# A change to a kernel

A Trainium2 kernel in raw Bass. Each change is traced through the code before it is run; then its result is given, and at the end why.

## The inputs

From the reference program:

~~~python
kernel_name = 'mk_gnn_resnorm_d1_gnn_r8_dae6a2'
_drawn_inputs = setup_inputs
def setup_inputs(seed: int=0):
    np.random.seed(seed)
    _w = jnp.asarray
    def _rec_inputs():
        import jax
        import jax.numpy as jnp
        _gk = jax.random.key(seed)
        x = -0.0005121 + 1.001 * jax.random.normal(jax.random.fold_in(_gk, 1), (6250, 64), jnp.float32)
        _s = jax.random.randint(jax.random.fold_in(_gk, 2), (100000,), 0, 6250, jnp.int32)
        _d = jax.random.randint(jax.random.fold_in(_gk, 3), (100000,), 0, 6250, jnp.int32)
        _loop = jnp.arange(6250, dtype=jnp.int32)
        src = jnp.concatenate([_s, _d, _loop])
        dst = jnp.concatenate([_d, _s, _loop])
        _o = jnp.argsort(dst, stable=True)
        src = src[_o]
        dst = dst[_o]
        return (x, src, dst)
    x, src, dst = _rec_inputs()
    def _L0_gnn_setup():
        import jax, jax.numpy as jnp
        import numpy as np
        N = 6250
        E = 100000
        IN_NF = 64
        HID = 128
        OUT_NF = 64
        L = 4
        EH = HID // 2
        C = 1.0
        def _w(k, shape):
            return jax.random.normal(k, shape, dtype=jnp.float32) / np.sqrt(shape[-2]).astype(np.float32)
        key = jax.random.key(seed)
        ks = jax.random.split(key, 10)
        h = jax.random.normal(ks[0], (N, IN_NF), dtype=jnp.float32)
        edges = jax.random.randint(ks[1], (2, E), 0, N, dtype=jnp.int32)
        return {'h': h, 'edges': edges, 'W_in': _w(ks[2], (IN_NF, HID)), 'b_in': jnp.zeros((HID,), jnp.float32), 'eW1': _w(ks[3], (L, 2 * HID, EH)), 'eb1': jnp.zeros((L, EH), jnp.float32), 'eW2': _w(ks[4], (L, EH, EH)), 'eb2': jnp.zeros((L, EH), jnp.float32), 'nW1': _w(ks[5], (L, HID + EH, HID)), 'nb1': jnp.zeros((L, HID), jnp.float32), 'nW2': _w(ks[6], (L, HID, HID)), 'nb2': jnp.zeros((L, HID), jnp.float32), 'W_out': _w(ks[7], (HID, OUT_NF)), 'b_out': jnp.zeros((OUT_NF,), jnp.float32)}
    _L0_gnn_all = _L0_gnn_setup()
    _L0_gnn_in = {k: v for k, v in _L0_gnn_all.items() if k in ('W_in', 'b_in', 'eW1', 'eb1', 'eW2', 'eb2', 'nW1', 'nb1', 'nW2', 'nb2', 'W_out', 'b_out')}
    del _L0_gnn_all
    return {'x': x, 'src': src, 'dst': dst, 'L0_gnn_W_in': _L0_gnn_in['W_in'], 'L0_gnn_b_in': _L0_gnn_in['b_in'], 'L0_gnn_eW1': _L0_gnn_in['eW1'], 'L0_gnn_eb1': _L0_gnn_in['eb1'], 'L0_gnn_eW2': _L0_gnn_in['eW2'], 'L0_gnn_eb2': _L0_gnn_in['eb2'], 'L0_gnn_nW1': _L0_gnn_in['nW1'], 'L0_gnn_nb1': _L0_gnn_in['nb1'], 'L0_gnn_nW2': _L0_gnn_in['nW2'], 'L0_gnn_nb2': _L0_gnn_in['nb2'], 'L0_gnn_W_out': _L0_gnn_in['W_out'], 'L0_gnn_b_out': _L0_gnn_in['b_out']}
def setup_inputs(seed=0):
    import zlib
    import numpy as np
    out = dict(_drawn_inputs(seed))
    spreads = {'L0_gnn_b_in': (0.0, 0.1),
     'L0_gnn_eb1': (0.0, 0.1),
     'L0_gnn_eb2': (0.0, 0.1),
     'L0_gnn_nb1': (0.0, 0.634),
     'L0_gnn_nb2': (0.0, 0.465),
     'L0_gnn_b_out': (0.0, 0.8)}
    factors = {}
    for name, (base, spread) in spreads.items():
        noise = np.random.default_rng([zlib.crc32(name.encode()), seed]).standard_normal(out[name].shape)
        drawn = base * np.exp(spread * noise) if base else spread * noise
        out[name] = jnp.asarray(drawn.astype(out[name].dtype))
    for name, factor in factors.items():
        out[name] = (out[name] * factor).astype(out[name].dtype)
    return out
~~~

## The kernel

This version passes the check below. Parts that the changes do not touch are left out, as marked.

~~~python
import concourse.bass as bass
from concourse import mybir
from contextlib import ExitStack
F32 = mybir.dt.float32
BF16 = mybir.dt.bfloat16
I32 = mybir.dt.int32
ALU = mybir.AluOpType
ACT = mybir.ActivationFunctionType
AX = mybir.AxisListType
DVE_ONLY = [mybir.EngineType.DVE]
ACT_ONLY = [mybir.EngineType.Activation]
P = 128
TPQ = 8
PPQ = TPQ // 2
DMA = 16
ROUND = 12582912.0
def done(n):
    return n + 1
def divisor(n, most, even_count=False):
    return max(d for d in range(1, most + 1) if n % d == 0 and not (even_count and (n // d) % 2))
def build_gnn(nc, x, src, dst, W_in, b_in, eW1, eb1, eW2, eb2, nW1, nb1, nW2, nb2, W_out, b_out, out):
    N, F = x.shape
    E = src.shape[0]
    H = W_in.shape[1]
    L, _, EH = eW1.shape
    assert H == P and EH * 2 == P and F == EH
    NT = divisor(N, P)
    NB = N // NT
    GT = divisor(NB, 5, even_count=True)
    NG = NB // GT
    NI = NB // 2
    NC = -(-E // P)
    CTAIL = E - (P - 1) * NC
    assert 0 < CTAIL <= NC and NC - CTAIL <= P
    SB = divisor(NC, 16, even_count=True)
    NBAT = NC // SB
    GPB = -(-SB // 2)
    CB = divisor(NC, P)
    MEAN = E / NB ** 2
    BT = -(-int((MEAN + MEAN ** 0.5) * NB) // P)
    BT += BT % 2
    C = BT * P // NB
    FASTT = NB * BT
    UNITS = [(u, min(TPQ, BT - u)) for u in range(0, BT, TPQ)]
    NU = len(UNITS)
    NQ = -(-((E + NB * (P - 1)) // P) // TPQ)
    NQ += NQ % 2
    T = NQ * TPQ
    TT = FASTT + 1 + T
    RBF, RBG = divisor(FASTT, P), divisor(T, P)
# ... lines 51 to 63 left out
    records = nc.dram_tensor("records", (P * TT, 2), I32).ap()
    cell_rows = nc.dram_tensor("cell_rows", (NC, P), F32).ap()
    dtile_rows = nc.dram_tensor("dtile_rows", (NC, P), BF16).ap()
    src_rows_d = nc.dram_tensor("src_rows_d", (FASTT, P), BF16).ap()
    dst_rows_d = nc.dram_tensor("dst_rows_d", (FASTT, P), BF16).ap()
    gen_rows_d = nc.dram_tensor("gen_rows_d", (T, P), BF16).ap()
    dst_table = nc.dram_tensor("dst_table", (N, EH), F32).ap()
    with ExitStack() as ctx:
        def sb(name, shape, dt, c=ctx):
            return c.enter_context(nc.sbuf_tensor(name, shape, dt))
        def sem(name, n=0):
            if n:
                return [ctx.enter_context(nc.semaphore(f"{name}{k}")) for k in range(n)]
            return ctx.enter_context(nc.semaphore(name))
# ... lines 78 to 106 left out
        g_dst = sb("g_dst", [P, T], I32)
        tile_bucket = sb("tile_bucket", [P, T], I32)
        trips = sb("trips", [P, 1], I32)
        with ExitStack() as early:
            tri = sb("tri", [P, P], F32, early)
            ones = sb("ones", [P, P], F32, early)
            before = sb("before", [P, 2, 2 * P], F32, early)
# ... lines 114 to 151 left out
            first = sb("first", [P, NB], F32, early)
            trips_i = sb("trips_i", [P, 2], I32, early)
            PADT = 512
# ... lines 155 to 166 left out
        agg = sb("agg", [P, NB, EH], F32)
# ... lines 168 to 178 left out
        idx_stage = sb("idx_stage", [P, 2, TPQ], I32)
        gath = sb("gath", [P, 2, TPQ * EH], F32)
        s1 = sb("s1", [P, 2, PPQ * P], F32)
        msg = sb("msg", [P, 2, TPQ, EH], F32)
        msg_r1 = sb("msg_r1", [P, 2, TPQ, EH], F32)
        msg3 = sb("msg3", [P, 2, TPQ, 3, EH], BF16)
        u_sb = sb("u_sb", [H, 2, NT], F32)
        stat = sb("stat", [P, 4, NB], F32)
        psum = ctx.enter_context(nc.psum_tensor("psum", [P, 8, 512], F32))
        def bank2(k):
            return psum[:, k:k + 2, :].rearrange("p b c -> p (b c)")
# ... lines 190 to 200 left out
        turn = sem("turn")
# ... lines 202 to 215 left out
        batch_done = sem("batch_done", 2)
        looked = sem("looked")
        grouped = sem("grouped")
        count_set = sem("count_set")
        look_read = sem("look_read")
        rk = sem("rk")
# ... lines 222 to 225 left out
        tile_step = sem("tile_step")
        weights, b2_step, b1_zero = sem("weights"), sem("b2_step"), sem("b1_zero")
        tab_ps, tab_sum, tab_hi, tab_r, tab_mid, tab_done = (sem(n) for n in
            ("tab_ps", "tab_sum", "tab_hi", "tab_r", "tab_mid", "tab_done"))
        table_out = sem("table_out", 2)
        ids_in, pick_ready, pick_t_ready = sem("ids_in", 2), sem("pick_ready", 2), sem("pick_t_ready", 2)
        rows_ready, pre_ready, s1_ready, z_ready = (sem(n, 2) for n in ("rows_ready", "pre_ready", "s1_ready", "z_ready"))
        hi_ready, msg3_ready, agg_ready = sem("hi_ready", 2), sem("msg3_ready", 2), sem("agg_ready", 2)
        msg_set = sem("msg_set")
        bucket_out = sem("bucket_out", 2)
        split_step = sem("split_step")
        g_ids_in, g_pick_ready, g_pick_t_ready = sem("g_ids_in", 2), sem("g_pick_ready", 2), sem("g_pick_t_ready", 2)
        g_rows_ready, g_idx_ready, gathered = sem("g_rows_ready", 2), sem("g_idx_ready", 2), sem("gathered", 2)
        g_pre_ready, g_s1_ready, g_z_ready = (sem(n, 2) for n in ("g_pre_ready", "g_s1_ready", "g_z_ready"))
        g_msg_ready, g_agg_ready, g_added = (sem(n, 2) for n in ("g_msg_ready", "g_agg_ready", "g_added"))
# ... lines 241 to 244 left out
        N_WEIGHTS = 11
        N_CONSTS = 7
        SU = NI * NU
        block = ctx.enter_context(nc.Block())
        def unit(i, n):
            return (i, n) if n >= 0 else (i - 1, n + 2 * NU)
        def over_units(eng, step, lag):
            for n in range(2 * NU):
                step(0, n, first=True)
            if NI > 1:
                with eng.Fori(1, NI) as i:
                    for n in range(2 * NU):
                        step(i, n)
            for n in range(lag):
                step(NI, n, last=True)
        @block.sync
        def _(sp):
            x_v = x.rearrange("(i p) f -> p i f", p=NT)
            sp.dma_start(x_sb[0:NT, :, :], x_v).then_inc(loaded, DMA)
            sp.dma_start(W_in_sb[:, :], W_in).then_inc(loaded, DMA)
            sp.dma_start(b_in_sb[:, :], b_in.rearrange("(h o) -> h o", o=1)).then_inc(loaded, DMA)
            sp.dma_start(W_out_sb[:, :], W_out).then_inc(loaded, DMA)
# ... lines 267 to 277 left out
            with sp.Fori(0, NBAT // 2) as j:
                for s in range(2):
                    at = bass.ds((2 * j + s) * SB, SB)
                    sp.wait_ge(batch_done[s], done(j))
                    sp.dma_start(cell_bc[:, s, :], cell_rows[at, :].rearrange("t p -> (t p)").partition_broadcast(P)).then_inc(bc_in[s], DMA)
                    sp.dma_start(dtile_bc[:, s, :], dtile_rows[at, :].rearrange("t p -> (t p)").partition_broadcast(NB)).then_inc(bc_in[s], DMA)
# ... lines 284 to 298 left out
            with sp.Fori(0, L) as l:
# ... lines 300 to 311 left out
                def ids(i, n, first=False, last=False):
                    b, (u, tiles) = n // NU, UNITS[n % NU]
                    s, cnt = n % 2, l * SU + i * NU + n // 2
                    sp.wait_ge(pick_ready[s], done(2 * cnt))
                    for k, d in enumerate((src_rows_d, dst_rows_d)):
                        sp.dma_start(ids_bc[:, s, k, 0:tiles * P],
                                     d[bass.ds((2 * i + b) * BT + u, tiles), :].rearrange("t p -> (t p)")
                                     .partition_broadcast(P)).then_inc(ids_in[s], DMA)
# ... lines 320 to 331 left out
                for s in range(2):
                    sp.wait_ge(pick_ready[s], done(2 * (l + 1) * SU))
                    sp.sem_inc(turn, 1)
                with sp.Fori(0, n_trips) as j:
                    for s in range(2):
                        it = l * n_trips + j
                        sp.wait_ge(g_pick_ready[s], done(it))
                        sp.dma_start(ids_bc[:, s, 0, :], gen_rows_d[bass.ds((2 * j + s) * TPQ, TPQ), :]
                                     .rearrange("t p -> (t p)").partition_broadcast(P)).then_inc(g_ids_in[s], DMA)
                for s in range(2):
                    sp.wait_ge(g_pick_ready[s], done((l + 1) * n_trips))
                    sp.sem_inc(turn, 1)
            sp.wait_ge(h_ready, (L + 1) * NB)
            sp.dma_start(x_fin[0:NT, :, :], x_v).then_inc(x_back, DMA)
            sp.wait_ge(o_ready, 1)
            sp.dma_start(out.rearrange("(i p) f -> p i f", p=NT), y[0:NT, :, :]).then_inc(stored, DMA)
            sp.wait_ge(stored, DMA)
        @block.gpsimd
        def _(pool):
            G = nc.gpsimd
            for to, pattern, b0, mult in ((lane, [[1, P]], 0, 0), (part, [[1, 1]], 0, 1), (tile_i, [[1, NB]], 0, 0),
                                          (col_no, [[1, NC]], P - NC, 0), (tile_no, [[1, T]], 0, 0)):
                G.iota(to[:, :], pattern, base=b0, channel_multiplier=mult,
                       allow_small_or_imprecise_dtypes=True).then_inc(consts, 1)
            G.memset(src_raw[:, :], N).then_inc(consts, 1)
            G.memset(dst_raw[:, :], 0).then_inc(consts, 1)
            G.memset(pads[:, :, 0], -1).then_inc(pad_set, 1)
            G.memset(pads[:, :, 1], 0).then_inc(pad_set, 1)
            pool.wait_ge(padded, DMA * -(-TT // PADT))
            with pool.Fori(0, NBAT // 2) as j:
                for s in range(2):
                    pool.wait_ge(staged[s], 3 * (j + 1))
                    pool.sem_inc(turn, 1)
                    for c in range(SB):
                        G.indirect_dma_start(
                            out=records, out_offset=bass.IndirectOffsetOnAxis(ap=pos_stage[:, s, c:c + 1], axis=0),
                            in_=rec_stage[:, s, c, :], in_offset=None).then_inc(scattered[s], DMA)
            pool.wait_ge(sorted_, 4)
            more = pool.value_load(trips[0:1, 0:1], min_val=1, max_val=NQ // 2 - 1)
            n_trips = more + 1
            with pool.Fori(0, L) as l:
                with pool.Fori(0, n_trips) as j:
                    for s in range(2):
                        pool.wait_ge(g_idx_ready[s], l * n_trips + j + 1)
                        pool.sem_inc(turn, 1)
                        for t in range(TPQ):
                            G.indirect_dma_start(
                                out=gath[:, s, t * EH:(t + 1) * EH], out_offset=None, in_=dst_table,
                                in_offset=bass.IndirectOffsetOnAxis(ap=idx_stage[:, s, t:t + 1], axis=0),
                            ).then_inc(gathered[s], DMA)
        @block.vector
        def _(v):
            V = nc.vector
            for s_ in (*pick_ready, *g_pick_ready, *g_added, *bucket_out, *batch_done, rk, tile_step, look_read, count_set, split_step):
                v.sem_inc(s_, done(0))
            n_seq = [0]
            def step(ins):
                n_seq[0] += 1
                ins.then_inc(seq, 1)
                v.wait_ge(seq, n_seq[0])
            def bc(ap, shape, *dims):
                for d in dims:
                    ap = ap.unsqueeze(d)
                return ap.to_broadcast(shape)
            v.wait_ge(consts, N_CONSTS)
            step(V.tensor_scalar(ident[:, :], lane[:, :], part[:, 0:1], None, ALU.is_equal))
            step(V.tensor_copy(ident_b[:, :], ident[:, :]))
            step(V.tensor_scalar(tri[:, :], lane[:, :], part[:, 0:1], None, ALU.is_gt))
            step(V.memset(ones[:, :], 1.0))
            step(V.memset(ones_b[:, :], 1.0))
# ... lines 402 to 410 left out
            def tile_of(to, f, tmp, size=NT):
                step(V.tensor_scalar(tmp, f, 1.0 / size, -(size - 1) / (2.0 * size), ALU.mult, ALU.add))
                step(V.tensor_scalar(to, tmp, ROUND, -ROUND, ALU.add, ALU.add))
# ... lines 414 to 428 left out
            def one_hots(s, at, sems):
                for oh, t in ((oh_dt, dtile), (oh_st, stile)):
                    V.tensor_tensor(oh[:, s, :, :], bc(tile_i[:, :], [P, SB, NB], 1),
                                    bc(t[:, at], [P, SB, NB], 2), ALU.is_equal).then_inc(sems[s], 1)
# ... lines 433 to 458 left out
            RK = GPB + 6
            def batch(j, s, first_time=False):
                n_rk = (2 * j + s) * RK
                at = bass.ds((2 * j + s) * SB, SB)
                one_hots(s, at, oh_ready)
                v.wait_ge(bc_in[s], 2 * DMA * (j + 1))
                V.tensor_scalar(oh_d[:, s, :], dtile_bc[:, s, :], part[0:NB, 0:1], None,
                                ALU.is_equal).then_inc(oh_ready[s], 1)
                for g in range(GPB):
                    c0 = 2 * g
                    k = min(2, SB - c0)
                    gs = (s * GPB + g) % 2
                    n = (2 * j + s) * GPB + g
                    v.wait_ge(grouped, n + 1)
                    v.wait_ge(count_set, done(n))
                    V.tensor_tensor(look[:, 1 - gs, 0, :], look[:, gs, 0, :], group_ps[gs], ALU.add).then_inc(count_set, 1)
                    for m in range(k):
                        V.scalar_tensor_tensor(eq[:, m, 0:(m + 1) * P], cell_bc[:, s, c0 * P:(c0 + m + 1) * P],
                                               cell[:, bass.ds((2 * j + s) * SB + c0 + m, 1)], before[:, m, 0:(m + 1) * P],
                                               ALU.is_equal, ALU.mult, accum_out=r_in[:, s, c0 + m:c0 + m + 1])
                    v.wait_ge(looked, n + 1)
                    V.tensor_tensor(prod[:, gs, 0:k, :, :],
                                    look_ps[:, gs, 0:k * 2 * NB].rearrange("p (c w i) -> p c w i", w=2, i=NB),
                                    bc(oh_st[:, s, c0:c0 + k, :], [P, k, 2, NB], 2), ALU.mult).then_inc(look_read, 1)
                    v.wait_ge(look_read, done(n + 1))
                    V.reduce_sum(r_cell[:, s, c0:c0 + k, :], prod[:, gs, 0:k, :, :], AX.X).then_inc(rk, 1)
                v.wait_ge(rk, done(n_rk + GPB))
                base_at = r_cell[:, s, 0:SB, 1]
                V.tensor_tensor(f_d[:, :], base[:, at], base_at, ALU.subtract)
                V.tensor_tensor(f_r[:, :], r_cell[:, s, 0:SB, 0], r_in[:, s, :], ALU.add).then_inc(rk, 1)
                v.wait_ge(rk, done(n_rk + GPB + 1))
                V.scalar_tensor_tensor(f_t[:, :], f_r[:, :], float(C), f_d[:, :], ALU.is_lt, ALU.mult)
                V.tensor_tensor(f_u[:, :], f_r[:, :], base_at, ALU.add).then_inc(rk, 1)
                v.wait_ge(rk, done(n_rk + GPB + 2))
                V.tensor_tensor(f_lin[:, :], f_t[:, :], f_u[:, :], ALU.add).then_inc(rk, 1)
                v.wait_ge(rk, done(n_rk + GPB + 3))
                V.tensor_scalar(f_lo[:, :], f_lin[:, :], P - 1, None, ALU.bitwise_and).then_inc(rk, 1)
                V.tensor_scalar(f_hi[:, :], f_lin[:, :], 7, None, ALU.logical_shift_right).then_inc(rk, 1)
                v.wait_ge(rk, done(n_rk + GPB + 5))
                if not first_time:
                    v.wait_ge(scattered[s], DMA * SB * j)
                V.scalar_tensor_tensor(pos_stage[:, s, :], f_lo[:, :], float(TT), f_hi[:, :],
                                       ALU.mult, ALU.add).then_inc(staged[s], 1)
                V.tensor_copy(f_d[:, 0:1], f_d[:, 0:1]).then_inc(rk, 1)
                v.wait_ge(rk, done(n_rk + RK))
                v.sem_inc(batch_done[s], 1)
# ... lines 505 to 513 left out
            def transposed(k, r, n):
                v.wait_ge(t_done, k)
                if k > 3:
                    v.wait_ge(t_out, DMA * (k - 3))
                V.tensor_copy(rows_t[0:r, 0:n * P], t_ps[0:r, 0:n * P]).then_inc(t_copied, 1)
# ... lines 519 to 535 left out
            with v.Fori(0, L) as l:
                v.wait_ge(weights, DMA * N_WEIGHTS * (l + 1))
                B2 = 8
                def b2(k, ins):
                    ins.then_inc(b2_step, 1)
                    v.wait_ge(b2_step, l * B2 + k)
# ... lines 542 to 549 left out
                for g in range(NG + 2):
# ... lines 551 to 558 left out
                    if 1 <= g <= NG:
# ... lines 560 to 563 left out
                        V.tensor_tensor(tab_r1[0:NT, s, :, :], tab_f[0:NT, s, :, :], table[0:NT, at, 0, :],
                                        ALU.subtract).then_inc(tab_r, 1)
                    if g >= 2:
                        s, n, at = g % 2, l * NG + g - 2, slice((g - 2) * GT, (g - 1) * GT)
                        v.wait_ge(tab_mid, n + 1)
                        V.tensor_tensor(table[0:NT, at, 2, :], tab_r1[0:NT, s, :, :], table[0:NT, at, 1, :],
                                        ALU.subtract).then_inc(tab_done, 1)
                def cells(i, n, first=False, last=False):
                    if not last:
                        b, (u, tiles) = n // NU, UNITS[n % NU]
                        s, cnt = n % 2, l * SU + i * NU + n // 2
                        v.wait_ge(ids_in[s], 2 * DMA * (cnt + 1))
                        v.wait_ge(pre_ready[s], done(cnt))
                        for k in range(2):
                            V.tensor_scalar(pick[:, s, k, 0:tiles * P], ids_bc[:, s, k, 0:tiles * P], part[:, 0:1], None,
                                            ALU.is_equal).then_inc(pick_ready[s], 1)
                    if not (first and n < 2) and not (last and n > 1):
                        i2, n2 = unit(i, n - 2)
                        tiles, s, cnt = UNITS[n2 % NU][1], n2 % 2, l * SU + i2 * NU + n2 // 2
                        m2 = 2 * (l * 2 * SU + i2 * 2 * NU + n2)
                        v.wait_ge(hi_ready[s], cnt + 1)
                        V.tensor_tensor(msg_r1[:, s, 0:tiles, :], msg[:, s, 0:tiles, :], msg3[:, s, 0:tiles, 0, :],
                                        ALU.subtract).then_inc(split_step, 1)
                        v.wait_ge(split_step, done(m2 + 1))
                        V.tensor_copy(msg3[:, s, 0:tiles, 1, :], msg_r1[:, s, 0:tiles, :]).then_inc(split_step, 1)
                    if not (first and n < 1) and not (last and n > 0):
                        i1, n1 = unit(i, n - 1)
                        b, (u, tiles) = n1 // NU, UNITS[n1 % NU]
                        s, cnt = n1 % 2, l * SU + i1 * NU + n1 // 2
                        v.wait_ge(agg_ready[s], done(cnt))
                        V.tensor_tensor(pick_t[:, s, 0:tiles, :], bc(lane[:, :], [P, tiles, P], 1),
                                        bc(recv[:, bass.ds((2 * i1 + b) * BT + u, tiles)], [P, tiles, P], 2),
                                        ALU.is_equal).then_inc(pick_t_ready[s], 1)
                    if not (first and n < 2) and not (last and n > 1):
                        i2, n2 = unit(i, n - 2)
                        tiles, s = UNITS[n2 % NU][1], n2 % 2
                        v.wait_ge(split_step, done(m2 + 2))
                        V.tensor_tensor(msg3[:, s, 0:tiles, 2, :], msg_r1[:, s, 0:tiles, :], msg3[:, s, 0:tiles, 1, :],
                                        ALU.subtract).then_inc(msg3_ready[s], 1)
                    if not (first and n < 3) and not (last and n > 2):
                        i3, n3 = unit(i, n - 3)
                        if n3 % NU == NU - 1:
                            b = n3 // NU
                            cnt3 = l * SU + i3 * NU + n3 // 2
                            v.wait_ge(agg_ready[n3 % 2], done(cnt3 + 1))
                            V.reduce_sum(agg[:, bass.ds(2 * i3 + b, 1), :].rearrange("p o e -> p (o e)"),
                                         agg_ps[:, b, 0:3 * EH].rearrange("p (k e) -> p e k", e=EH),
                                         AX.X).then_inc(bucket_out[b], 1)
                over_units(v, cells, 3)
                more = v.value_load(trips[0:1, 0:1], min_val=1, max_val=NQ // 2 - 1)
                n_trips = more + 1
                v.wait_ge(bucket_out[0], done((l + 1) * NI))
                v.wait_ge(bucket_out[1], done((l + 1) * NI))
                def prepare(q, it, s):
                    v.wait_ge(g_ids_in[s], DMA * (it + 1))
                    v.wait_ge(g_pre_ready[s], done(it))
                    V.tensor_scalar(pick[:, s, 0, :], ids_bc[:, s, 0, :], part[:, 0:1], None,
                                    ALU.is_equal).then_inc(g_pick_ready[s], 1)
                    v.wait_ge(g_agg_ready[s], done(it))
                    V.tensor_tensor(pick_g[:, s, :, :], bc(lane[:, :], [P, TPQ, P], 1),
                                    bc(g_recv[:, bass.ds(q * TPQ, TPQ)], [P, TPQ, P], 2),
                                    ALU.is_equal).then_inc(g_pick_t_ready[s], 1)
                def add(q, it, s):
                    _, bucket = nc.values_load_multi_w_load_instructions(
                        tile_bucket[0:1, bass.ds(q * TPQ, TPQ)], engines=DVE_ONLY, min_val=0, max_val=NB - 1,
                        skip_runtime_bounds_check_because="a count of buckets that end before is 0 to NB - 1")
                    v.wait_ge(g_agg_ready[s], done(it + 1))
                    for k in range(TPQ):
                        if k:
                            v.wait_ge(g_added[s], done(it * TPQ + k))
                        else:
                            v.wait_ge(g_added[1 - s], done((it + s) * TPQ))
                        where = agg[:, bass.ds(bucket[k], 1), :].rearrange("p o e -> p (o e)")
                        V.tensor_tensor(where, where, agg_ps[:, s, k * EH:(k + 1) * EH], ALU.add).then_inc(g_added[s], 1)
# ... lines 638 to 666 left out
            Y, SQ, ST = y[0:NT, :, :], sq[0:NT, :, :], stat[0:NT, :, :]
# ... lines 668 to 678 left out
        def _(act):
            A = nc.scalar
# ... lines 681 to 686 left out
            for g in range(NG):
# ... lines 688 to 694 left out
                A.activation(hT[:, g * GT * NT:(g + 1) * GT * NT].rearrange("h (i c) -> h i c", c=NT),
                             grp_ps[s][:, 0:GT * P].rearrange("h (i c) -> h i c", c=P)[:, :, 0:NT],
                             ACT.Identity, bias=b_in_sb[:, 0:1]).then_inc(h_ready, GT)
            def batch(j, s, first_time=False):
                if not first_time:
                    act.wait_ge(scattered[s], DMA * SB * j)
                at = bass.ds((2 * j + s) * SB, SB)
                A.copy(rec_stage[:, s, :, 0], src_raw[:, at]).then_inc(staged[s], 1)
                A.copy(rec_stage[:, s, :, 1], dst_raw[:, at]).then_inc(staged[s], 1)
            act.wait_ge(look_ready, 1)
            for s in range(2):
                batch(0, s, first_time=True)
            with act.Fori(1, NBAT // 2) as j:
                for s in range(2):
                    batch(j, s)
            act.wait_ge(sorted_, 4)
            with act.Fori(0, L) as l:
                for g in range(NG + 1):
                    if g < NG:
                        act.wait_ge(tab_sum, l * NG + g + 1)
                        A.copy(table[0:NT, g * GT:(g + 1) * GT, 0, :], tab_f[0:NT, g % 2, :, :]).then_inc(tab_hi, 1)
                    if g:
                        act.wait_ge(tab_r, l * NG + g)
                        A.copy(table[0:NT, (g - 1) * GT:g * GT, 1, :], tab_r1[0:NT, (g - 1) % 2, :, :]).then_inc(tab_mid, 1)
                act.wait_ge(tab_done, (l + 1) * NG)
                def bucket_rows(i, b):
                    A.copy(rows[0:NT, b, :, :], table[0:NT, bass.ds(2 * i + b, 1), :, 0:EH]
                           .rearrange("p o k e -> p (o k) e")).then_inc(rows_ready[b], 1)
                def cells(i, n, first=False, last=False):
                    if not last:
                        s, cnt = n % 2, l * SU + i * NU + n // 2
                        tiles = UNITS[n % NU][1]
                        act.wait_ge(pre_ready[s], done(cnt + 1))
                        act.wait_ge(z_ready[s], done(cnt))
                        A.activation(s1[:, s, 0:tiles // 2 * P], pre_ps[:, s, 0:tiles // 2 * P],
                                     ACT.Silu).then_inc(s1_ready[s], 1)
                        if n % NU == NU - 1:
                            bucket_rows(i + 1, n // NU)
                    if not (first and n < 1) and not (last and n > 0):
                        i1, n1 = unit(i, n - 1)
                        tiles, s, cnt = UNITS[n1 % NU][1], n1 % 2, l * SU + i1 * NU + n1 // 2
                        act.wait_ge(z_ready[s], done(cnt + 1))
                        act.wait_ge(agg_ready[s], done(cnt))
                        A.activation(msg[:, s, 0:tiles, :].rearrange("p t e -> p (t e)"), z_ps[:, s, 0:tiles * EH],
                                     ACT.Silu).then_inc(msg_set, 1)
                        m1 = l * 2 * SU + i1 * 2 * NU + n1
                        act.wait_ge(msg_set, m1 + 1)
                        A.copy(msg3[:, s, 0:tiles, 0, :], msg[:, s, 0:tiles, :]).then_inc(hi_ready[s], 1)
                for b in range(2):
                    bucket_rows(0, b)
                over_units(act, cells, 1)
                more = act.value_load(trips[0:1, 0:1], min_val=1, max_val=NQ // 2 - 1)
                n_trips = more + 1
                def stage_indices(q, it, s):
                    act.wait_ge(g_pre_ready[s], done(it))
                    A.copy(idx_stage[:, s, :], g_dst[:, bass.ds(q * TPQ, TPQ)]).then_inc(g_idx_ready[s], 1)
                def stage_rows(q, it, s):
                    _, bucket = nc.values_load_multi_w_load_instructions(
                        tile_bucket[0:1, bass.ds(q * TPQ, TPQ)], engines=ACT_ONLY, min_val=0, max_val=NB - 1,
                        skip_runtime_bounds_check_because="a count of buckets that end before is 0 to NB - 1")
                    for k in range(TPQ):
                        A.copy(rows_g[0:NT, s, k, :, :],
                               table[0:NT, bass.ds(bucket[k], 1), :, 0:EH].rearrange("p o k e -> p (o k) e"),
                               ).then_inc(g_rows_ready[s], 1)
                def silus(it, s, ahead=None):
                    act.wait_ge(g_pre_ready[s], done(it + 1))
                    act.wait_ge(g_z_ready[s], done(it))
                    A.activation(s1[:, s, :], pre_ps[:, s, :], ACT.Silu).then_inc(g_s1_ready[s], 1)
                    if ahead is not None:
                        stage_indices(ahead, it + 1, s)
                    act.wait_ge(g_z_ready[s], done(it + 1))
                    act.wait_ge(g_agg_ready[s], done(it))
                    A.activation(msg[:, s, :, :].rearrange("p t e -> p (t e)"), z_ps[:, s, :],
                                 ACT.Silu).then_inc(g_msg_ready[s], 1)
                    if ahead is not None:
                        stage_rows(ahead, it + 1, s)
                for s in range(2):
                    act.wait_ge(table_out[s], DMA * (NG // 2) * (l + 1))
                    stage_indices(s, l * n_trips, s)
                    stage_rows(s, l * n_trips, s)
                for s in range(2):
                    act.wait_ge(agg_ready[s], done((l + 1) * SU))
                with act.Fori(0, more) as j:
                    for s in range(2):
                        silus(l * n_trips + j, s, ahead=2 * j + 2 + s)
# ... lines 780 to 790 left out
        def _(pe):
            def mm(o, a, b, start=True, stop=True):
                return nc.tensor.matmul(o, a, b, start=start, stop=stop)
# ... lines 794 to 810 left out
            def transpose(k, a, r, n, i):
                pe.wait_ge(t_ready, k)
                if k > 1:
                    pe.wait_ge(t_copied, k - 1)
                for m in range(n):
                    last = mm(t_ps[0:r, m * P:(m + 1) * P], a[:, m * r:(m + 1) * r], i[:, :])
                last.then_inc(t_done, 1)
# ... lines 818 to 822 left out
            Z = zeros_b[:, 0:NB]
# ... lines 824 to 857 left out
            with pe.Fori(0, L) as l:
# ... lines 859 to 869 left out
                def before_silu(i, n):
                    b, (u, tiles) = n // NU, UNITS[n % NU]
                    s, cnt, half = n % 2, l * SU + i * NU + n // 2, tiles // 2 * P
                    pe.wait_ge(s1_ready[s], done(cnt))
                    pe.wait_ge(pick_ready[s], done(2 * (cnt + 1)))
                    pe.wait_ge(rows_ready[b], l * (NI + 1) + i + 1)
                    at = pieces(tiles, u)
                    ends = {h: max(k for k, p in enumerate(at) if p[0] == h) for h in range(2)
                            if any(p[0] == h for p in at)}
                    for k in range(3):
                        for h in range(2):
                            mm(pre_ps[h * EH:(h + 1) * EH, s, 0:half], rows[0:NT, b, k, :],
                               pick[0:NT, s, 0, h * half:(h + 1) * half], start=k == 0, stop=k == 2 and h not in ends)
                    for m, (h, c0, w, d) in enumerate(at):
                        for k in range(3):
                            last = mm(pre_ps[h * EH:(h + 1) * EH, s, c0:c0 + w], table[0:NT, d, k, EH:P],
                                      pick[0:NT, s, 1, h * half + c0:h * half + c0 + w],
                                      start=False, stop=k == 2 and m == ends[h])
                    last.then_inc(pre_ready[s], 1)
                def second(i, n):
                    tiles, s, cnt = UNITS[n % NU][1], n % 2, l * SU + i * NU + n // 2
                    pe.wait_ge(s1_ready[s], done(cnt + 1))
                    mm(z_ps[:, s, 0:tiles * EH], ones_b[:, :],
                       b2_parts[:, 0:tiles, :].rearrange("p t e -> p (t e)"), stop=False)
                    for k in range(tiles // 2):
                        last = mm(z_ps[:, s, k * P:(k + 1) * P], s1[:, s, k * P:(k + 1) * P], w2_sb[:, :],
                                  start=False, stop=k == tiles // 2 - 1)
                    last.then_inc(z_ready[s], 1)
                def sums(i, n):
                    b, (u, tiles) = n // NU, UNITS[n % NU]
                    s, cnt = n % 2, l * SU + i * NU + n // 2
                    pe.wait_ge(pick_t_ready[s], cnt + 1)
                    pe.wait_ge(msg3_ready[s], cnt + 1)
                    if u == 0:
                        pe.wait_ge(bucket_out[b], done(l * NI + i))
                    for m in range(tiles):
                        t = m // 2 + (m % 2) * (tiles // 2)
                        last = mm(agg_ps[:, b, 0:3 * EH], pick_t[:, s, t, :],
                                  msg3[:, s, m, :, :].rearrange("p k e -> p (k e)"),
                                  start=u + m == 0, stop=u + m == BT - 1)
                    last.then_inc(agg_ready[s], 1)
                def cells(i, n, first=False, last=False):
                    if not last:
                        before_silu(i, n)
                    if not (first and n < 1) and not (last and n > 0):
                        second(*unit(i, n - 1))
                    if not (first and n < 2):
                        sums(*unit(i, n - 2))
                over_units(pe, cells, 2)
                more = pe.value_load(trips[0:1, 0:1], min_val=1, max_val=NQ // 2 - 1)
                n_trips = more + 1
                for s in range(2):
                    pe.wait_ge(s1_ready[s], done((l + 1) * SU))
                    pe.wait_ge(hi_ready[s], (l + 1) * SU)
                    pe.wait_ge(bucket_out[s], done((l + 1) * NI))
                pe.sem_inc(turn, 1)
                with pe.Fori(0, n_trips) as j:
                    for s in range(2):
                        it = l * n_trips + j
                        pe.wait_ge(gathered[s], DMA * TPQ * (it + 1))
                        pe.wait_ge(g_s1_ready[s], done(it))
                        for k in range(PPQ):
                            mm(pre_ps[:, s, k * P:(k + 1) * P], gath[:, s, k * P:(k + 1) * P], ident[:, :],
                               start=k == 0, stop=False)
                        pe.wait_ge(g_pick_ready[s], done(it + 1))
                        pe.wait_ge(g_rows_ready[s], TPQ * (it + 1))
                        for k in range(PPQ):
                            for p3 in range(3):
                                for h in range(2):
                                    t = 2 * k + h
                                    last = mm(pre_ps[h * EH:(h + 1) * EH, s, k * P:(k + 1) * P],
                                              rows_g[0:NT, s, t, p3, :], pick[0:NT, s, 0, t * P:(t + 1) * P],
                                              start=False, stop=k == PPQ - 1 and p3 == 2)
                        last.then_inc(g_pre_ready[s], 1)
                        pe.wait_ge(g_msg_ready[s], done(it))
                        mm(z_ps[:, s, :], ones_b[:, :], b2_parts[:, :, :].rearrange("p t e -> p (t e)"), stop=False)
# ... lines 946 to 984 left out
_INS = ['x', 'src', 'dst'] + ['L0_gnn_' + n for n in
                              ('W_in', 'b_in', 'eW1', 'eb1', 'eW2', 'eb2', 'nW1', 'nb1', 'nW2', 'nb2', 'W_out', 'b_out')]
def kernel(**inputs):
# ... lines 988 to 993 left out
    for name in _INS:
        a = _np.ascontiguousarray(inputs[name])
        arrays[f"in_{name}_dram"] = a
        args.append(nc.dram_tensor(f"in_{name}_dram", a.shape, _mybir.dt.from_np(a.dtype), kind="ExternalInput").ap())
    shape = tuple(arrays["in_x_dram"].shape)
    args.append(nc.dram_tensor("out_dram", shape, _mybir.dt.float32, kind="ExternalOutput").ap())
# ... lines 1000 to 1003 left out
~~~

## The check

Each version is built for the chip and then run in the instruction-level simulator with its race detector on. The run must end, and the outputs must be finite and agree with the reference within bounds. A version can fail by a data race, a semaphore race, a deadlock, NaN or inf, wrong values, a read of memory that it has not written, or a refusal by the build. The simulator fills memory that was never written with NaN and refuses most reads of bytes that still belong to an earlier tile. The race detector takes semaphore waits and drains, with what follows from them, as order. Queue order serves between TensorE's matmuls and transposes, except in the row-tile case below; on another engine it does not order a compute instruction's write after an earlier compute instruction's read, whatever the distance. It also counts as data races, when nothing orders them, two engines on one PSUM bank and 32-partition quadrant, reads included; two matmuls from different row tiles of one tiling mode into one bank and quadrant; and two Pool instructions in which different Q7 cores both read or both write the same 16 partitions, the cores being counted from each operand's start partition. A wait on an engine's compute instruction covers its earlier compute instructions. Most reads of SBUF or PSUM bytes last written under another tensor's name are refused, padding included.

## Change 1, to the kernel above

~~~diff
--- before.py
+++ after.py
@@ -257,6 +257,10 @@
                         step(i, n)
             for n in range(lag):
                 step(NI, n, last=True)
+        def bc(ap, shape, *dims):
+            for d in dims:
+                ap = ap.unsqueeze(d)
+            return ap.to_broadcast(shape)
         @block.sync
         def _(sp):
             x_v = x.rearrange("(i p) f -> p i f", p=NT)
@@ -349,6 +353,7 @@
         @block.gpsimd
         def _(pool):
             G = nc.gpsimd
+            pool.sem_inc(split_step, done(0))
             for to, pattern, b0, mult in ((lane, [[1, P]], 0, 0), (part, [[1, 1]], 0, 1), (tile_i, [[1, NB]], 0, 0),
                                           (col_no, [[1, NC]], P - NC, 0), (tile_no, [[1, T]], 0, 0)):
                 G.iota(to[:, :], pattern, base=b0, channel_multiplier=mult,
@@ -370,29 +375,41 @@
             more = pool.value_load(trips[0:1, 0:1], min_val=1, max_val=NQ // 2 - 1)
             n_trips = more + 1
             with pool.Fori(0, L) as l:
-                with pool.Fori(0, n_trips) as j:
+                def gather(it, s):
+                    pool.wait_ge(g_idx_ready[s], it + 1)
+                    pool.sem_inc(turn, 1)
+                    for t in range(TPQ):
+                        G.indirect_dma_start(
+                            out=gath[:, s, t * EH:(t + 1) * EH], out_offset=None, in_=dst_table,
+                            in_offset=bass.IndirectOffsetOnAxis(ap=idx_stage[:, s, t:t + 1], axis=0),
+                        ).then_inc(gathered[s], DMA)
+                def cells(i, n, first=False):
+                    tiles, s, cnt = UNITS[n % NU][1], n % 2, l * SU + i * NU + n // 2
+                    m = 2 * (l * 2 * SU + i * 2 * NU + n)
+                    pool.wait_ge(hi_ready[s], cnt + 1)
+                    G.tensor_tensor(msg_r1[:, s, 0:tiles, :], msg[:, s, 0:tiles, :], msg3[:, s, 0:tiles, 0, :],
+                                    ALU.subtract).then_inc(split_step, 1)
+                    pool.wait_ge(split_step, done(m + 1))
+                    G.tensor_copy(msg3[:, s, 0:tiles, 1, :], msg_r1[:, s, 0:tiles, :]).then_inc(split_step, 1)
+                    pool.wait_ge(split_step, done(m + 2))
+                    G.tensor_tensor(msg3[:, s, 0:tiles, 2, :], msg_r1[:, s, 0:tiles, :], msg3[:, s, 0:tiles, 1, :],
+                                    ALU.subtract).then_inc(msg3_ready[s], 1)
+                for s in range(2):
+                    gather(l * n_trips, s)
+                over_units(pool, cells, 0)
+                with pool.Fori(1, n_trips) as j:
                     for s in range(2):
-                        pool.wait_ge(g_idx_ready[s], l * n_trips + j + 1)
-                        pool.sem_inc(turn, 1)
-                        for t in range(TPQ):
-                            G.indirect_dma_start(
-                                out=gath[:, s, t * EH:(t + 1) * EH], out_offset=None, in_=dst_table,
-                                in_offset=bass.IndirectOffsetOnAxis(ap=idx_stage[:, s, t:t + 1], axis=0),
-                            ).then_inc(gathered[s], DMA)
+                        gather(l * n_trips + j, s)
         @block.vector
         def _(v):
             V = nc.vector
-            for s_ in (*pick_ready, *g_pick_ready, *g_added, *bucket_out, *batch_done, rk, tile_step, look_read, count_set, split_step):
+            for s_ in (*pick_ready, *g_pick_ready, *g_added, *bucket_out, *batch_done, rk, tile_step, look_read, count_set):
                 v.sem_inc(s_, done(0))
             n_seq = [0]
             def step(ins):
                 n_seq[0] += 1
                 ins.then_inc(seq, 1)
                 v.wait_ge(seq, n_seq[0])
-            def bc(ap, shape, *dims):
-                for d in dims:
-                    ap = ap.unsqueeze(d)
-                return ap.to_broadcast(shape)
             v.wait_ge(consts, N_CONSTS)
             step(V.tensor_scalar(ident[:, :], lane[:, :], part[:, 0:1], None, ALU.is_equal))
             step(V.tensor_copy(ident_b[:, :], ident[:, :]))
@@ -577,15 +594,6 @@
                         for k in range(2):
                             V.tensor_scalar(pick[:, s, k, 0:tiles * P], ids_bc[:, s, k, 0:tiles * P], part[:, 0:1], None,
                                             ALU.is_equal).then_inc(pick_ready[s], 1)
-                    if not (first and n < 2) and not (last and n > 1):
-                        i2, n2 = unit(i, n - 2)
-                        tiles, s, cnt = UNITS[n2 % NU][1], n2 % 2, l * SU + i2 * NU + n2 // 2
-                        m2 = 2 * (l * 2 * SU + i2 * 2 * NU + n2)
-                        v.wait_ge(hi_ready[s], cnt + 1)
-                        V.tensor_tensor(msg_r1[:, s, 0:tiles, :], msg[:, s, 0:tiles, :], msg3[:, s, 0:tiles, 0, :],
-                                        ALU.subtract).then_inc(split_step, 1)
-                        v.wait_ge(split_step, done(m2 + 1))
-                        V.tensor_copy(msg3[:, s, 0:tiles, 1, :], msg_r1[:, s, 0:tiles, :]).then_inc(split_step, 1)
                     if not (first and n < 1) and not (last and n > 0):
                         i1, n1 = unit(i, n - 1)
                         b, (u, tiles) = n1 // NU, UNITS[n1 % NU]
@@ -594,22 +602,16 @@
                         V.tensor_tensor(pick_t[:, s, 0:tiles, :], bc(lane[:, :], [P, tiles, P], 1),
                                         bc(recv[:, bass.ds((2 * i1 + b) * BT + u, tiles)], [P, tiles, P], 2),
                                         ALU.is_equal).then_inc(pick_t_ready[s], 1)
-                    if not (first and n < 2) and not (last and n > 1):
-                        i2, n2 = unit(i, n - 2)
-                        tiles, s = UNITS[n2 % NU][1], n2 % 2
-                        v.wait_ge(split_step, done(m2 + 2))
-                        V.tensor_tensor(msg3[:, s, 0:tiles, 2, :], msg_r1[:, s, 0:tiles, :], msg3[:, s, 0:tiles, 1, :],
-                                        ALU.subtract).then_inc(msg3_ready[s], 1)
-                    if not (first and n < 3) and not (last and n > 2):
-                        i3, n3 = unit(i, n - 3)
-                        if n3 % NU == NU - 1:
-                            b = n3 // NU
-                            cnt3 = l * SU + i3 * NU + n3 // 2
-                            v.wait_ge(agg_ready[n3 % 2], done(cnt3 + 1))
-                            V.reduce_sum(agg[:, bass.ds(2 * i3 + b, 1), :].rearrange("p o e -> p (o e)"),
+                    if not (first and n < 4) and not (last and n > 3):
+                        i4, n4 = unit(i, n - 4)
+                        if n4 % NU == NU - 1:
+                            b = n4 // NU
+                            cnt = l * SU + i4 * NU + n4 // 2
+                            v.wait_ge(agg_ready[n4 % 2], done(cnt + 1))
+                            V.reduce_sum(agg[:, bass.ds(2 * i4 + b, 1), :].rearrange("p o e -> p (o e)"),
                                          agg_ps[:, b, 0:3 * EH].rearrange("p (k e) -> p e k", e=EH),
                                          AX.X).then_inc(bucket_out[b], 1)
-                over_units(v, cells, 3)
+                over_units(v, cells, 4)
                 more = v.value_load(trips[0:1, 0:1], min_val=1, max_val=NQ // 2 - 1)
                 n_trips = more + 1
                 v.wait_ge(bucket_out[0], done((l + 1) * NI))
@@ -708,6 +710,8 @@
                 for s in range(2):
                     batch(j, s)
             act.wait_ge(sorted_, 4)
+            more = act.value_load(trips[0:1, 0:1], min_val=1, max_val=NQ // 2 - 1)
+            n_trips = more + 1
             with act.Fori(0, L) as l:
                 for g in range(NG + 1):
                     if g < NG:
@@ -716,6 +720,13 @@
                     if g:
                         act.wait_ge(tab_r, l * NG + g)
                         A.copy(table[0:NT, (g - 1) * GT:g * GT, 1, :], tab_r1[0:NT, (g - 1) % 2, :, :]).then_inc(tab_mid, 1)
+                def stage_indices(q, it, s):
+                    act.wait_ge(g_pre_ready[s], done(it))
+                    A.copy(idx_stage[:, s, :], g_dst[:, bass.ds(q * TPQ, TPQ)]).then_inc(g_idx_ready[s], 1)
+                for s in range(2):
+                    act.wait_ge(table_out[s], DMA * (NG // 2) * (l + 1))
+                for s in range(2):
+                    stage_indices(s, l * n_trips, s)
                 act.wait_ge(tab_done, (l + 1) * NG)
                 def bucket_rows(i, b):
                     A.copy(rows[0:NT, b, :, :], table[0:NT, bass.ds(2 * i + b, 1), :, 0:EH]
@@ -743,11 +754,6 @@
                 for b in range(2):
                     bucket_rows(0, b)
                 over_units(act, cells, 1)
-                more = act.value_load(trips[0:1, 0:1], min_val=1, max_val=NQ // 2 - 1)
-                n_trips = more + 1
-                def stage_indices(q, it, s):
-                    act.wait_ge(g_pre_ready[s], done(it))
-                    A.copy(idx_stage[:, s, :], g_dst[:, bass.ds(q * TPQ, TPQ)]).then_inc(g_idx_ready[s], 1)
                 def stage_rows(q, it, s):
                     _, bucket = nc.values_load_multi_w_load_instructions(
                         tile_bucket[0:1, bass.ds(q * TPQ, TPQ)], engines=ACT_ONLY, min_val=0, max_val=NB - 1,
@@ -769,8 +775,6 @@
                     if ahead is not None:
                         stage_rows(ahead, it + 1, s)
                 for s in range(2):
-                    act.wait_ge(table_out[s], DMA * (NG // 2) * (l + 1))
-                    stage_indices(s, l * n_trips, s)
                     stage_rows(s, l * n_trips, s)
                 for s in range(2):
                     act.wait_ge(agg_ready[s], done((l + 1) * SU))
@@ -911,16 +915,15 @@
                 def cells(i, n, first=False, last=False):
                     if not last:
                         before_silu(i, n)
+                    if not (first and n < 3):
+                        sums(*unit(i, n - 3))
                     if not (first and n < 1) and not (last and n > 0):
                         second(*unit(i, n - 1))
-                    if not (first and n < 2):
-                        sums(*unit(i, n - 2))
-                over_units(pe, cells, 2)
+                over_units(pe, cells, 3)
                 more = pe.value_load(trips[0:1, 0:1], min_val=1, max_val=NQ // 2 - 1)
                 n_trips = more + 1
                 for s in range(2):
                     pe.wait_ge(s1_ready[s], done((l + 1) * SU))
-                    pe.wait_ge(hi_ready[s], (l + 1) * SU)
                     pe.wait_ge(bucket_out[s], done((l + 1) * NI))
                 pe.sem_inc(turn, 1)
                 with pe.Fori(0, n_trips) as j:
~~~

### Trace

1. The hunks, in order.
 - `bc` moves from the vector block to the enclosing scope.
 - Pool presets `split_step` with `done(0)`.
 - Pool's layer body now does `gather` for trip 0 of both slots, then new `cells` with three ops on `msg`, `msg_r1` and `msg3`, then gathers for trips 1 up.
 - Vector drops its `split_step` preset and the three split ops with their `hi_ready` and `split_step` waits. Its bucket reduce goes from lag 3 to lag 4.
 - Scalar loads `trips` before the layer loop. `stage_indices` for the first trip of both slots moves ahead of the `tab_done` wait, behind both `table_out` waits.
 - TensorE runs `sums` at lag 3, ahead of `second`, and drops its final `hi_ready` wait.

2. Sizes. N=6250 gives NT=125, NB=50, GT=5, NG=10 and NI=25. E=206250 gives MEAN=82.5, BT=36, and UNITS of 8,8,8,8,4 tiles, so NU=5. One `i` has 10 units and each slot gets 5 of them. SU=125. NQ=208.

3. Names. `bc` is a closure over nothing and is still visible in the vector block. Pool's `cells(i, n, first=False)` is called with `first=True` and plainly. Lag 0 means `last=True` is never passed, so the missing parameter does no harm.

4. `split_step` counts. Preset 1. Unit 0 has m=0: the subtract brings 2, and the wait is done(1)=2. The copy brings 3, and the wait is done(2)=3. Unit 1 has m=2, with waits 4 and 5 met exactly by its own ops. Layer 1, unit 0 has m=2·250=500, and 250 units have added 500. Every printed increment now comes from Pool, with a wait after each, so no other increment can meet one. Vector's preset is gone, so nothing is counted twice.

5. Pool operands. All six views are SBUF, start at partition 0 and cover 128 partitions. No PSUM is touched, which the Trainium skill's GPSIMD page forbids. That page also warns that successive Pool instructions do not order the Q7 cores. Here every core reads only its own partitions, and each RAW has a semaphore wait anyway. fp32 and bf16 inputs are computed in fp32 by the ordinary path, so the three-part split keeps its values.

6. Does Pool's subtract of unit n overwrite `msg_r1[s]` while unit n-2's third op reads it? Pool waits `hi_ready[s] >= cnt+1`. Scalar's msg activation before that waited `agg_ready[s], done(cnt)`, which TensorE gives after `msg3_ready[s] >= cnt`, the increment of that third op. The same chain covers the copy into `msg3[...,1,:]` against TensorE's read of the old `msg3`, and Scalar's write of `msg[s]` against Pool's read of it. The RAW on `msg` and `msg3[...,0,:]` is closed by `hi_ready`.

7. `z_ps` reuse. `second(n-1)` writes slot (n-1)%2, last read by Scalar for unit n-3. `second` itself has no wait for that read. In step n, `sums(n-3)` now comes first and waits `msg3_ready` for n-3, which follows Pool's wait on `hi_ready`, which follows the activation. At first=True: n=3 runs sums(0), then second(2), slot 0. In the loop at n=0: sums of (i-1,7), then second of (i-1,9), slot 1. At last: n=0 does sums 7 and second 9, n=1 sums 8, n=2 sums 9. The swap in order is exactly what keeps this safe. second(0) and second(1) come before any sums, as they did before.

8. The removed final `hi_ready` wait on TensorE. It protected `z_ps` in the general phase. All 125 `sums` per slot have by then waited `msg3_ready`, which implies all `hi_ready` counts. Closed by `pe.wait_ge(msg3_ready[s], cnt + 1)`.

9. `agg_ps`. Vector's lag 4: with first, n=4..9 gives units 0..5; in the loop n=0..3 gives units 6..9 of i-1; last n=0..3 gives 6..9. Buckets end at units 4 and 9, each reduced once. The wait is `agg_ready[n4 % 2], done(cnt + 1)`, the unit's own completion. TensorE starts bank b again six units after that bucket's last unit and waits `bucket_out[b]`, `done(l*NI+i)`. Meanwhile it writes the other b. No concurrent bank access appears.

10. Could the longer lag lock up? Vector step n issues pick(n), then waits sums(n-3). TensorE step n needs pick(n), given, and silu(n-2), from Scalar step n-2. sums(n-3) needs pick_t(n-3), from Vector step n-2, and msg3(n-3), from Scalar step n-2 through Pool; that activation needs second(n-3), TensorE step n-2, and sums(n-5). Scalar step n waits second(n-1) and sums(n-3), both TensorE step n. The reduce waits sums(n-4), TensorE step n-1. `bucket_out` needed at TensorE step n comes from Vector step n-5. At the tail, pick_t(9) waits sums(7), which needs no later item. Every dependence points back or to an earlier op of the same step.

11. Vector's lost waits. Its writes to `pick` still wait `pre_ready`, those to `pick_t` wait `agg_ready`. Before the general phase its last reduce has waited the completion of unit 9's sums, which covers TensorE's earlier reads.

12. Early staging on Scalar. `g_pre_ready[s], done(l*n_trips)` holds once the prior layer's trips ended; TensorE had waited `gathered` before that increment, so `idx_stage` and `gath` are free. `g_dst` and `trips` are read after `sorted_` 4; their writers are left out, but Scalar has also waited Vector's `tab_sum` of this layer before `g_dst`. Both `table_out` waits precede both stagings, so the early gather sees a whole `dst_table`. Stores into it for the next layer come after all this layer's trips, as before.

13. Does the `table_out` wait sit in a cycle? Scalar has by then issued all `tab_hi` and `tab_mid`, so Vector can finish `tab_done`. The SP store lines are left out, and nothing printed makes them depend on Scalar's later work. Pool waits for `g_idx_ready` before its cells, and that arrives before Scalar's cells begin.

14. Gather counts. Trips 0, then 1..n_trips-1, with n_trips at least 2: each slot gets 8·16 per trip, matching `DMA * TPQ * (it + 1)`. Trip j+1 indices follow `g_pre_ready` done(it+1), so shares of one semaphore do not mix. `stage_rows` for the first trips follows the `g_pre_ready` wait in Scalar's program, which keeps `rows_g` protected.

15. Weighing. No fault found. The riskiest access is TensorE's write of `z_ps` in `second`, closed by the `msg3_ready` wait in `sums(n-3)` placed before it. Residual risk lies in left-out SP table lines and in builder handling of Scalar's hoisted registers. The forecast is a pass.

Verdict before the run: it passes the check (chance of passing: 88 in 100).

### Result

The version passed the check.

## Why change 1 passed

A near version failed with a data race:

~~~text
RaceCondition: Single-core race (core 0)
READ(dst_table) without proper synchronization with prior op WRITE(dst_table) that updates table_out1 to 80, but this READ only waited on table_out1 >= 64. Both are SDMA packets (numbered per (queue, engine) ring, over the whole run, in the order their producers registered them): prior is packets on HWDGE queue of SP (qSPDynamicHW) engines 0,1,2,3,4 (#291 on engine 0); current is packet #1614 on SWDGE queue 0 (qPoolDynamic) engine 10: different DMA queues, and nothing but a waited semaphore orders packets across queues. Remedy: wait the earlier DMA's semaphore before issuing the later one.
[cut]
~~~

From that version to this one:

~~~diff
--- before.py
+++ after.py
@@ -726,4 +726,5 @@
                 for s in range(2):
                     act.wait_ge(table_out[s], DMA * (NG // 2) * (l + 1))
+                for s in range(2):
                     stage_indices(s, l * n_trips, s)
                 act.wait_ge(tab_done, (l + 1) * NG)
~~~

The easiest place to break was the early gather. Each gather in Pool's `gather` takes `in_=dst_table`, and its indices may name any row, so even slot 0 needs every store to the table. Those stores count on two semaphores. With NG = 10, `DMA * (NG // 2) * (l + 1)` is 80 on each in the first layer. Pool itself waits only `g_idx_ready[s]`, so it inherits whatever Scalar had waited before that index copy.

The passing version finishes both `act.wait_ge(table_out[s], ...)` waits, and a second `for s in range(2):` then opens for `stage_indices`. The near version lacked that second loop header: slot 0's copy followed only the `table_out[0]` wait. Its message fits: the READ of `dst_table` knew `table_out1 >= 64`, and the last write brings it to 80. The reader is likely slot 0's first gather; the message gives a packet, not the slot.

The original kernel had the same interleaved waits, but after `over_units(act, cells, 1)`. The printed lines do not show which wait ordered the odd stores there. The deciding rule is in the message and in the Trainium skill's DMA page: only a waited completion semaphore orders a DMA on Pool's queue that reads what one on SP's queue wrote.

On a chip. No chip run of this version is shown, and a pass in the simulator leaves that open.

The trace in hindsight. The forecast was right. Step 12 decided it: "Both `table_out` waits precede both stagings".

Step 7 is false in "`second` itself has no wait for that read". `second(n-1)` waits `s1_ready[s], done(cnt + 1)`; Scalar issues that silu in its step n-1, after the `z_ps` read of unit n-3 in its step n-2, and a wait on an engine's compute instruction covers its earlier compute instructions. So "exactly what keeps this safe" is false too, and step 15 repeats it by closing `z_ps` with `sums(n-3)`.

Step 15 also named `z_ps` as the riskiest access; the near run points to `dst_table`.

Step 5 miscounts in "All six views are SBUF": Pool's three ops use five distinct views, `msg`, `msg_r1` and the three parts of `msg3`, in eight operands. What it says of them does not depend on the count.

Step 13 rested on left-out SP lines; the pass settles its doubt over a cycle and step 15's over the hoisted registers, for the simulator only.

To carry over. When an indirect gather is moved earlier and its table is stored under several semaphores, check that Pool knows every store complete before the first gather, as here by the full count of every one waited before the first index hand-off, not only the one whose slot number matches.
